# Two layers: linear recurrence with gated MLP, then latent attention with routing

A Trainium2 kernel in Tile, and a series of changes to it. Each change is traced through the code, then its result is given.

The kernel keeps 4096 tokens in SBUF as eight chunks of 512 and runs a recurrent layer with a GELU feed-forward part, then a latent-attention layer with a router. The attention loop covers 64 units, eight per chunk. Two consecutive units share one query group, whose `qg` tile gets its lower 64 partitions from `query_lat` and its upper 64 from the DMAs of `query_move`. TensorE fills PSUM tiles from `ps_m1` (five slots) and `ps_sc` (three slots), ScalarE and VectorE evacuate them, GpSimd takes part of the elementwise work and SyncE issues most of the loop's DMAs. Groups, keys and value products are prepared a few iterations ahead or behind, in tags with one to six slots, and Tile derives the semaphores and slot releases from the order in which the code touches each tile.

## The inputs

The reference program's inputs, by name, type and shape:

~~~text
L0_attn_x: float32 [16, 256, 256]
L0_attn_nu_log: float32 [32]
L0_attn_theta_log: float32 [32]
L0_attn_B_re: float32 [32, 256]
L0_attn_B_im: float32 [32, 256]
L0_attn_C_re: float32 [256, 32]
L0_attn_C_im: float32 [256, 32]
L0_attn_D: float32 [256]
L0_ffn_proj1: float32 [1024, 256]
L0_ffn_proj1_bias: float32 [1024]
L0_ffn_proj2: float32 [256, 1024]
L0_ffn_proj2_bias: float32 [256]
L0_ffn_gate_w: float32 [256, 8]
L1_attn_Wq: float32 [256, 3072]
L1_attn_Wkv_a: float32 [256, 128]
L1_attn_kv_norm_w: float32 [64]
L1_attn_Wkv_b: float32 [64, 4096]
L1_attn_Wo: float32 [2048, 256]
L1_ffn_base_w: float32 [256, 256]
L1_ffn_base_b: float32 [256]
L1_ffn_router_w: float32 [8, 256]
L1_ffn_router_b: float32 [8]
L1_ffn_lora_A: float32 [8, 256, 16]
L1_ffn_lora_B: float32 [8, 16, 256]
~~~

## The kernel

This version passes the check below. Parts that the changes do not touch are left out, as marked.

~~~python
import math
from contextlib import ExitStack
import numpy as np
import concourse.bass as bass
import concourse.tile as tile
from concourse import mybir
from concourse.masks import make_causal_mask, make_identity
from concourse._compat import with_exitstack
F32 = mybir.dt.float32
I32 = mybir.dt.int32
AF = mybir.ActivationFunctionType
ALU = mybir.AluOpType
AX = mybir.AxisListType
PSUM = bass.MemoryType.PSUM
P = 128
B, S, D = 16, 256, 256
NTOK = B * S
CH = 512
NCH = NTOK // CH
TPC = CH // P
NST = 32
FF = 1024
NFC = FF // P
NH = 16
NPAIR = NH // 2
NOPE, ROPE, VD, KVL = 128, 64, 128, 64
HR = ROPE // 2
NE, LR = 8, 16
LN_EPS = 1e-5
RMS_EPS = 1.1920928955078125e-07
LORA_SCALE = 32.0 / 16.0
BIG = 1e30
NWARM = 8
MAGIC = 12582912.0
@with_exitstack
def tile_two_layers(ctx: ExitStack, tc: tile.TileContext, d: dict, out: bass.AP):
    nc = tc.nc
    class InOrder:
        def __init__(self, engine):
            self.engine, self.last = engine, None
        def __getattr__(self, name):
            def call(*args, **kw):
                r = getattr(self.engine, name)(*args, **kw)
                if self.last is not None:
                    tc.add_manual_dep(
# ... lines 46 to 55 left out
        def __init__(self):
            self.todo, self.done, self.marks = [], 0, {}
        def mark(self, name):
            self.marks[name] = self.done + len(self.todo)
# ... lines 60 to 76 left out
    const = ctx.enter_context(tc.tile_pool(name="const", bufs=1))
    xpool = ctx.enter_context(tc.tile_pool(name="xres", bufs=1))
    w1 = ctx.enter_context(tc.tile_pool(name="w1", bufs=1))
    x_dram = d["x"].rearrange("b s d -> (b s) d")
    out_dram = out.rearrange("b s d -> (b s) d")
    X = []
    for ch in range(NCH):
        xt = xpool.tile([P, TPC, D], F32, tag=f"x{ch}", name=f"x{ch}")
        X.append(xt)
    def load_x(ch, e=nc.sync):
        e.dma_start(
            X[ch], x_dram[ch * CH : (ch + 1) * CH, :].rearrange("(j p) e -> p j e", p=P)
        )
    ident = const.tile([P, P], F32, tag="ident", name="ident")
    make_identity(nc, ident)
    mhalf = const.tile([P, TPC], F32, tag="mhalf", name="mhalf")
    nc.gpsimd.memset(mhalf, -0.5)
    phalf = const.tile([P, 1], F32, tag="phalf", name="phalf")
    nc.gpsimd.memset(phalf, 0.5)
    halfpi = const.tile([P, 1], F32, tag="halfpi", name="halfpi")
    nc.gpsimd.memset(halfpi, math.pi / 2)
    rot_q = const.tile([P, 2, S], F32, tag="rot_q", name="rot_q")
    kmask = const.tile([P, 32], F32, tag="kmask", name="kmask")
    rope_k = const.tile([P, 3, TPC, HR], F32, tag="rope_k", name="rope_k")
    desc = const.tile([P, TPC, NE], F32, tag="desc", name="desc")
    wlat = w1.tile([P, 2, NH, KVL], F32, tag="wlat", name="wlat")
    wrope = w1.tile([P, 2, NH // 4, 2, 4, HR], F32, tag="wrope", name="wrope")
    wkva = w1.tile([P, 2, P], F32, tag="wkva", name="wkva")
    wout = w1.tile([P, NPAIR, D], F32, tag="wout", name="wout")
    wmid = w1.tile([P, 2, P + NE], F32, tag="wmid", name="wmid")
    wbase = w1.tile([P, 2, D], F32, tag="wbase", name="wbase")
    wlb = w1.tile([P, D], F32, tag="wlb", name="wlb")
    bb_bc = w1.tile([P, D], F32, tag="bb_bc", name="bb_bc")
    rb_bc = w1.tile([P, NE], F32, tag="rb_bc", name="rb_bc")
    kvw_bc = w1.tile([P, KVL], F32, tag="kvw_bc", name="kvw_bc")
# ... lines 112 to 134 left out
    def layer_norm(pool, src, dst, tag, v=nc.vector, g=nc.gpsimd, between=None):
        st = pool.tile([P, TPC, 6], F32, tag="ln_st", name=f"st_{tag}")
        mv = pool.tile([P, TPC, 2], F32, tag="ln_mv", name=f"mv_{tag}")
        ve = pool.tile([P, TPC], F32, tag="ln_ve", name=f"ve_{tag}")
        rs = pool.tile([P, TPC], F32, tag="ln_rs", name=f"rs_{tag}")
# ... lines 140 to 152 left out
    def transpose_rows(psum, ptag, src, dst, tag, a=nc.scalar, v=nc.vector):
        for c in range(2):
            ps = psum.tile([P, CH], F32, tag=ptag, name=f"tp_{tag}_{c}")
# ... lines 156 to 163 left out
    def bc(ap, n):
        return ap.unsqueeze(1).to_broadcast([ap.shape[0], n, ap.shape[1]])
    def bc_in(ap, n):
        return ap.unsqueeze(2).to_broadcast([ap.shape[0], ap.shape[1], n])
    sm1 = ctx.enter_context(tc.tile_pool(name="sm1", bufs=2))
    x1 = ctx.enter_context(tc.tile_pool(name="x1", bufs=2))
    ak = ctx.enter_context(tc.tile_pool(name="ak1", bufs=2))
    qm = ctx.enter_context(tc.tile_pool(name="qm1", bufs=2))
    qr = ctx.enter_context(tc.tile_pool(name="qr1", bufs=1))
    qp = ctx.enter_context(tc.tile_pool(name="q1", bufs=2))
# ... lines 174 to 178 left out
    def m1(name, shape):
        return place["pool"].tile(shape, F32, tag=place["tag"], name=name)
# ... lines 181 to 185 left out
    def norm_begin(ch, ve=ve, gp=gp):
        k = chunks[ch]
        st = sm1.tile([P, TPC, 6], F32, tag="ln_st", name=f"st_1_{ch}")
        k.mv = sm1.tile([P, TPC, 2], F32, tag="ln_mv", name=f"mv_1_{ch}")
        v = sm1.tile([P, TPC], F32, tag="ln_ve", name=f"ve_1_{ch}")
        k.rs = sm1.tile([P, TPC], F32, tag="ln_rs", name=f"rs_1_{ch}")
        for j in range(TPC):
            ve.bn_stats(st[:, j, :], X[ch][:, j, :])
        for j in range(TPC):
            ve.bn_aggr(k.mv[:, j, :], st[:, j, :])
        ve.tensor_scalar(v, k.mv[:, :, 1], LN_EPS, None, ALU.add)
        gp.tensor_tensor(k.rs, v, mhalf, ALU.pow)
    def norm_end(ch):
        k = chunks[ch]
        k.xn = x1.tile([P, TPC, D], F32, tag="xn", name=f"xn1_{ch}", bufs=1)
        for j in range(TPC):
            ve.tensor_scalar(
                k.xn[:, j, :], X[ch][:, j, :], k.mv[:, j, 0:1], k.rs[:, j : j + 1],
                ALU.subtract, ALU.mult,
            )
    def transpose_chunk(ch):
        k = chunks[ch]
        k.xnT = x1.tile([P, 2, CH], F32, tag="xnT", name=f"xnT1_{ch}")
        for c in range(2):
            ps = m1(f"tp_1_{ch}_{c}", [P, CH])
            for j in range(TPC):
                pe.transpose(ps[:, j * P : (j + 1) * P], k.xn[:, j, c * P : (c + 1) * P], ident)
            ac.copy(k.xnT[:, c, :], ps)
    def kv_begin(ch):
        k = chunks[ch]
        k.pkv = pkv = m1(f"pkv_{ch}", [P, TPC, P])
        for j in range(TPC):
            for c in range(2):
                pe.matmul(
                    pkv[:, j, :], k.xnT[:, c, j * P : (j + 1) * P], wkva[:, c, :],
                    start=(c == 0), stop=(c == 1),
                )
        k.row = ak.tile([P, TPC, P], F32, tag="row", name=f"row_{ch}")
        k.tmp = tmp = ak.tile([P, 3, TPC, KVL], F32, tag="tmp", name=f"tmp_{ch}", bufs=1)
        sq, ra, rb = tmp[:, 0], tmp[:, 1], tmp[:, 2]
        ss = sm1.tile([P, TPC], F32, tag="ss", name=f"ss_{ch}")
        k.rk = sm1.tile([P, TPC], F32, tag="rk", name=f"rk_{ch}")
        ac.activation(sq, pkv[:, :, 0:KVL], AF.Square)
        x1_ = pkv[:, :, KVL : KVL + HR]
        x2_ = pkv[:, :, KVL + HR : P]
        ve.tensor_tensor(ra[:, :, 0:HR], x1_, rope_k[:, 0], ALU.mult)
        ve.tensor_tensor(ra[:, :, HR:ROPE], x2_, rope_k[:, 0], ALU.mult)
        ve.tensor_tensor(rb[:, :, 0:HR], x2_, rope_k[:, 1], ALU.mult)
        ve.tensor_tensor(rb[:, :, HR:ROPE], x1_, rope_k[:, 2], ALU.mult)
        ve.tensor_reduce(ss, sq, AX.X, ALU.add)
        ve.tensor_scalar(ss, ss, 1.0 / KVL, RMS_EPS, ALU.mult, ALU.add)
        gp.tensor_tensor(k.rk, ss, mhalf, ALU.pow)
        gp.tensor_tensor(k.row[:, :, KVL:P], ra, rb, ALU.add)
    def kv_end(ch):
        k = chunks[ch]
        sq = k.tmp[:, 0]
        ve.tensor_tensor(sq, k.pkv[:, :, 0:KVL], bc_in(k.rk, KVL), ALU.mult)
        ve.tensor_tensor(k.row[:, :, 0:KVL], sq, bc(kvw_bc, TPC), ALU.mult)
    def key_chunk(ch):
        k = chunks[ch]
        pk = m1(f"pk_{ch}", [P, CH])
        for j in range(TPC):
            pe.transpose(pk[:, j * P : (j + 1) * P], k.row[:, j, :], ident)
        k.kT = ak.tile([P, CH], F32, tag="kT", name=f"kT_{ch}")
        ac.copy(k.kT, pk)
    def router_chunk(ch):
        k = chunks[ch]
        lg = sm1.tile([P, TPC, NE], F32, tag="lg", name=f"lg_{ch}")
        mid = ak.tile([P, TPC, P], F32, tag="tmp", name=f"mid_{ch}", bufs=1)
# ... lines 255 to 267 left out
        def t3(name):
            return sm1.tile([P, TPC, NE], F32, tag=name, name=f"{name}_{ch}")
        def t2(name):
            return sm1.tile([P, TPC], F32, tag=name, name=f"{name}_{ch}")
# ... lines 272 to 282 left out
        def exps(m):
            ve.tensor_tensor(ex, lg, bc_in(m, NE), ALU.subtract)
            ac.activation(ex, ex, AF.Exp)
# ... lines 286 to 300 left out
    G = 4
    NG = NH // G
    NQ = S // 32
    SCALE = 1.0 / math.sqrt(NOPE + ROPE)
# ... lines 305 to 307 left out
    def query_mm(n, t):
        q = groups[n]
        ch, g = divmod(n, NG)
        k = chunks[ch]
        if t == 0:
            q.qg = qp.tile([P, CH // 32, G, 32], F32, tag="qg", name=f"qg_{n}")
            q.rot = qr.tile([P, 2, CH], F32, tag="qrot", name=f"qrot_{n}")
            q.mul, q.ps = [None, None], [None] * 4
        q.ps[t] = ps = m1(f"pq_{n}_{t}", [P, CH])
        for c in range(2):
            if t < 2:
                w = wrope[:, c, g, t, :, :].rearrange("p h f -> p (h f)")
            else:
                h0 = g * G + 2 * (t - 2)
                w = wlat[:, c, h0 : h0 + 2, :]
            pe.matmul(ps, w, k.xnT[:, c, :], start=(c == 0), stop=(c == 1))
    def query_mul(n, t):
        q = groups[n]
        q.mul[t] = m = qm.tile([P, 2, CH], F32, tag="qmul", name=f"qmul_{n}_{t}")
        for r in range(2):
            ve.tensor_tensor(
                m[:, r, :].rearrange("p (b s) -> p b s", b=2),
                q.ps[t].rearrange("p (b s) -> p b s", b=2),
                bc(rot_q[:, r, :], 2), ALU.mult,
            )
    def query_lat(n, t):
        q = groups[n]
        for hh in range(2):
            ac.mul(
                q.qg[0:64, :, 2 * (t - 2) + hh, :],
                q.ps[t][64 * hh : 64 * hh + 64, :].rearrange("p (a q) -> p a q", q=32), SCALE,
            )
    def query_rot(n):
        q = groups[n]
        m0, m1_ = q.mul
        gp.tensor_tensor(q.rot[:, 0, :], m0[:, 0, :], m1_[:, 1, :], ALU.subtract)
        gp.tensor_tensor(q.rot[:, 1, :], m1_[:, 0, :], m0[:, 1, :], ALU.add)
    def query_move(n):
        q = groups[n]
        for r in range(2):
            for h in range(G):
                sp.dma_start(
                    q.qg[64 + 32 * r : 96 + 32 * r, :, h, :],
                    q.rot[32 * h : 32 * h + 32, r, :].rearrange("p (a q) -> p a q", q=32),
                )
    with ExitStack() as l0:
        w0 = l0.enter_context(tc.tile_pool(name="w0", bufs=1))
        sm = l0.enter_context(tc.tile_pool(name="sm0", bufs=3))
        a2 = l0.enter_context(tc.tile_pool(name="a0", bufs=2))
        hpool = l0.enter_context(tc.tile_pool(name="h0", bufs=10))
        banks_r = l0.enter_context(tc.tile_pool(name="ps0r", bufs=1, space=PSUM))
        banks_f = l0.enter_context(tc.tile_pool(name="ps0f", bufs=1, space=PSUM))
        def bank_of(shape, tag, name):
            pool = banks_f if tag[0] == "f" else banks_r
            return pool.tile(shape, F32, tag=tag, name=name)
        class Ring:
            def __init__(self, *names):
                self.names, self.n = names, 0
            def tile(self, shape, dtype, tag, name):
                self.n += 1
                return bank_of(shape, self.names[(self.n - 1) % len(self.names)], name)
        FIRST = 3
# ... lines 370 to 372 left out
        wraw = [qm.tile([P, NH, ROPE], F32, tag="qmul", name=f"wraw{c}") for c in range(2)]
        p1T = w0.tile([P, 2, FF], F32, tag="p1T", name="p1T")
        p2T = w0.tile([P, NFC, D], F32, tag="p2T", name="p2T")
        b1 = w0.tile([P, NFC], F32, tag="b1", name="b1")
        b2_bc = w0.tile([P, D], F32, tag="b2_bc", name="b2_bc")
        d_bc = w0.tile([P, D], F32, tag="d_bc", name="d_bc")
        bst = w0.tile([P, D], F32, tag="bst", name="bst")
        cst = w0.tile([P, D], F32, tag="cst", name="cst")
        sgn = w0.tile([P, 3], F32, tag="sgn", name="sgn")
        par = w0.tile([P, 2], F32, tag="par", name="par")
# ... lines 383 to 386 left out
        def load_p1(e, f0, f1):
            e.dma_start(p1T[:, :, f0:f1], p1d[:, :, f0:f1])
# ... lines 389 to 406 left out
        def norm0(ch, between=None):
            xn = a2.tile([P, TPC, D], F32, tag="xn", name=f"xn0_{ch}")
            layer_norm(sm, X[ch], xn, f"0_{ch}", v0, g0, between)
            return xn
        def turn0(ch, xn):
            xnT = a2.tile([P, 2, CH], F32, tag="xnT", name=f"xnT0_{ch}")
# ... lines 413 to 421 left out
        def exp_of(x, n, tag):
            t = [w0.tile([P, n], F32, tag=f"e{tag}{i}", name=f"e{tag}{i}") for i in range(5)]
            ki = w0.tile([P, n], I32, tag=f"e{tag}k", name=f"e{tag}k")
# ... lines 425 to 442 left out
        def tiny(name, n=1):
            return w0.tile([P, n], F32, tag=name, name=name)
# ... lines 445 to 477 left out
        bT = w0.tile([P, 2, 2 * NST], F32, tag="bT", name="bT")
        bsc = w0.tile([P, D], F32, tag="bsc", name="bsc")
        pv.tensor_scalar(bsc[0 : 2 * NST, :], bst[0 : 2 * NST, :], gs[0 : 2 * NST], None, ALU.mult)
        later.mark("gain")
        rot = w0.tile([P, 8, 2], F32, tag="rot", name="rot")
# ... lines 483 to 500 left out
        ct = w0.tile([P, S], F32, tag="ct", name="ct")
        stb = w0.tile([P, S], F32, tag="stb", name="stb")
        dtmp = w0.tile([P, 2, S // 2], F32, tag="dtmp", name="dtmp")
# ... lines 504 to 516 left out
        sns = w0.tile([P, S], F32, tag="sns", name="sns")
        pv.tensor_scalar(sns, stb, sgn[:, 1:2], -1.0, ALU.mult, ALU.mult)
        decay = w0.tile([P, S], F32, tag="decay", name="decay")
# ... lines 520 to 522 left out
        def turn_b():
            psb = ps_mm.tile([P, 2, 2 * NST], F32, tag="mm", name="psb")
# ... lines 525 to 529 left out
        csc = w0.tile([P, D], F32, tag="csc", name="csc")
        pv.tensor_scalar(csc, cst, sgn[:, 1:2], None, ALU.mult)
        HG = 4
        folds = {}
        def fold_load(g):
            hs = slice(g * HG, (g + 1) * HG)
            big = qp.tile([P, 2, HG, D], F32, tag="qg", name=f"wqn_wo{g}")
            small = qm.tile([P, 2, HG, KVL], F32, tag="qmul", name=f"wkb_wvb{g}")
# ... lines 538 to 545 left out
        def fold_keys(g, ring, v):
            wqn, wo, wkb, wvb = folds[g]
            hs = slice(g * HG, (g + 1) * HG)
            psq = ring.tile([P, 2, HG // 2, 2, KVL], F32, tag="mm", name=f"psq{g}")
# ... lines 550 to 556 left out
        def fold_values(g, ring, a):
            wqn, wo, wkb, wvb = folds[g]
            prs = slice(g * HG // 2, (g + 1) * HG // 2)
            pso = ring.tile([P, HG // 2, D], F32, tag="mm", name=f"pso{g}")
# ... lines 561 to 566 left out
        def fold_heads(g):
            fold_load(g)
            fold_keys(g, ps_mm, nc.vector)
            fold_values(g, ps_mm, nc.scalar)
        def hidden(ch, xnT, hT, n=NFC):
            for fc in range(len(hT), len(hT) + n):
                ph = ps_mm.tile([P, CH], F32, tag="mm", name=f"ph_{ch}_{fc}")
                for c in range(2):
                    pe.matmul(
                        ph, p1T[:, c, fc * P : (fc + 1) * P], xnT[:, c, :],
                        start=(c == 0), stop=(c == 1),
                    )
                ht = hpool.tile([P, CH], F32, tag="hT", name=f"hT_{ch}_{fc}")
                a0.activation(ht, ph, AF.Gelu, bias=b1[:, fc : fc + 1])
                hT.append(ht)
            return hT
# ... lines 583 to 589 left out
        def recur_mm(ch, xnT, ring):
            pb = ring.tile([P, S], F32, tag="mm", name=f"pb_{ch}")
            for c in range(2):
                for b in range(2):
                    pe.matmul(
                        pb[64 * b : 64 * b + 64, :], bT[:, c, :],
                        xnT[:, c, b * S : (b + 1) * S], start=(c == 0), stop=(c == 1),
                    )
            return pb
        def recur_in(ch, pb):
            v = a2.tile([P, S], F32, tag="v", name=f"v_{ch}")
            w = a2.tile([P, S], F32, tag="w", name=f"w_{ch}")
            v0.tensor_tensor(v, pb, ct, ALU.mult)
            swapped(w, pb)
            return v, w
        def recur_scan(ch, v, w, ve, ge):
            ge.tensor_tensor(v, v, w, ALU.add)
            g = a2.tile([P, S], F32, tag="g", name=f"g_{ch}")
            ve.tensor_tensor_scan(g, decay, v, 0.0, ALU.mult, ALU.add)
            return g
        def recur_out(ch, g, w, ve, ge):
            swapped(w, g)
            h = a2.tile([P, S], F32, tag="hs", name=f"hs_{ch}")
            ve.tensor_tensor(h, g, ct, ALU.mult)
            ge.tensor_tensor(h, h, w, ALU.subtract)
            return h
        def recur(ch, xnT):
            v, w = recur_in(ch, recur_mm(ch, xnT, ps_mm))
            g = recur_scan(ch, v, w, nc.vector, nc.gpsimd)
            return recur_out(ch, g, w, nc.vector, nc.gpsimd)
        def mix_mm(ch, jp, hT, e):
            pf = ps_f.tile([P, 2, D], F32, tag="pf", name=f"pf_{ch}_{jp}")
# ... lines 622 to 630 left out
        def mix(ch, jp, hT, silu=True, v=nc.vector, a=nc.scalar):
            pf = mix_mm(ch, jp, hT, pe)
            zf = a2.tile([P, 2, D], F32, tag="zf", name=f"zf_{ch}_{jp}", bufs=3)
            v.tensor_tensor(zf, pf, bc(b2_bc, 2), ALU.add)
            if ch and silu:
                a.activation(zf, zf, AF.Silu)
            return zf
        def direct(ch, xn, g=nc.gpsimd):
            t = a2.tile([P, TPC, D], F32, tag="dx", name=f"dx_{ch}")
            dx = [t[:, 2 * b : 2 * b + 2, :] for b in range(2)]
            for b in range(2):
                g.tensor_tensor(dx[b], xn[:, 2 * b : 2 * b + 2, :], bc(d_bc, 2), ALU.mult)
            return dx if ch < FIRST or ch == NCH - 1 else t
        def outs(ch, h, dx, v=nc.vector, ring=ps_y):
            py = [
                ring.tile([P, 2, D], F32, tag="py", name=f"py_{ch}_{b}") for b in range(2)
            ]
            for j2 in range(2):
                for b in range(2):
                    rows = slice(64 * b, 64 * b + 64)
                    pe.matmul(
                        py[b][:, j2, :], h[rows, j2 * P : (j2 + 1) * P], csc[rows, :],
                        start=True, stop=True,
                    )
            for b in range(2):
                v.tensor_tensor(dx[b], py[b], dx[b], ALU.add)
        def finish0(ch, jp, dx, zf, e=nc.gpsimd):
            js = slice(2 * jp, 2 * jp + 2)
            e.tensor_tensor(dx[jp], dx[jp], zf, ALU.mult)
            e.tensor_tensor(X[ch][:, js, :], X[ch][:, js, :], dx[jp], ALU.add)
        FH, DH = FF // 2, D // 2
# ... lines 662 to 665 left out
        def a1(r, c):
            return p1T[:, c, FH * r : FH * (r + 1)]
        def b2(k, n):
            return p2T[:, 4 * k : 4 * k + 4, DH * n : DH * (n + 1)]
        def fast_weights1():
            w12 = x1.tile([P, 2, FH], F32, tag="xnT", name="w12")
            w56 = x1.tile([P, 2, FH], F32, tag="xn", name="w56", bufs=1)
            fw.w = {1: w12[:, 0], 2: w12[:, 1], 5: w56[:, 0], 6: w56[:, 1]}
            fw.w[7] = ak.tile([P, FH], F32, tag="kT", name="w7")
# ... lines 675 to 681 left out
            x36 = ak.tile([P, 2, S], F32, tag="row", name="x36")
            x417 = ak.tile([P, 3, S], F32, tag="tmp", name="x417", bufs=1)
            fw.x = {3: x36[:, 0], 4: x417[:, 0], 1: x417[:, 1]}
            fw.x6 = [x36[:, 1], w0.tile([P, S], F32, tag="bst", name="x6")]
            fw.x7 = [x417[:, 2], w0.tile([P, S], F32, tag="bsc", name="x7")]
            misc = qr.tile([P, 2, CH], F32, tag="qrot", name="misc")
            fw.f = misc[:, 0, :].rearrange("p (i s) -> p i s", i=2)
            fw.db = misc[:, 1, 0:DH]
        def fast_weights2():
            t12 = x1.tile([P, 2, 4, DH], F32, tag="xnT", name="t12")
            fw.t = {1: t12[:, 0], 2: t12[:, 1]}
            fw.t[3] = ak.tile([P, 4, DH], F32, tag="row", name="t3")
            fw.t[4] = ak.tile([P, 4, DH], F32, tag="kT", name="t4")
# ... lines 695 to 719 left out
        def hid_a(t, xnT):
# ... lines 721 to 728 left out
            c4 = hpool.tile([P, 2, S], F32, tag="hT", name=f"c4_{t}")
# ... lines 730 to 734 left out
        def gelu(q, k, a, src):
            for ii in range(2):
                fc = 4 * k + 2 * q.h + ii
                a0.activation(a[:, ii, :], src[:, ii, :], AF.Gelu, bias=b1[:, fc : fc + 1])
        def hid_c(t):
# ... lines 740 to 742 left out
            for n, key in ((0, (1, 0)), (1, (0, 1))):
                q.a[key] = a = hpool.tile([P, 2, S], F32, tag="hT", name=f"a{key[0]}{key[1]}_{t}")
                gelu(q, key[1], a, q.r[n])
        def hid_e(t):
# ... lines 747 to 749 left out
            q.a[1, 1] = hpool.tile([P, 2, S], F32, tag="hT", name=f"a11_{t}")
# ... lines 751 to 753 left out
        def sums(t, part=3):
            q = steps[t]
            a = q.a
            if part & 2:
                q.s = {n: hpool.tile([P, 2, S], F32, tag="hT", name=f"s{n}_{t}") for n in (1, 2)}
# ... lines 759 to 761 left out
            if part & 1:
                g0.tensor_tensor(q.s[2], q.s[1], a[0, 0], ALU.subtract)
        def sum4(t):
            q = steps[t]
            g0.tensor_tensor(q.a[0, 1], q.a[0, 1], q.s[2], ALU.subtract)
            q.s[4] = q.a[0, 1]
        def out_bank(ch, n):
            return bank_of([P, 2, 2, DH], f"f{n}", f"f{n}_{ch}")
        def prod(q, bank, z, left, right, first=False):
            for ii in range(2):
                for j2 in range(2):
                    pe.matmul(
                        bank[:, z, j2, :], left[:, ii, j2 * P : (j2 + 1) * P],
                        right[:, 2 * q.h + ii, :],
                        start=first and q.h == 0 and ii == 0 and j2 == 0,
                        stop=q.h == 1 and ii == 1, skip_group_check=True,
                    )
        outs_of = {}
# ... lines 780 to 799 left out
        def zf_early(ch):
            o, f = Out(), outs_of[ch]
            o.dx = [fw.dx[ch][:, 2 * b : 2 * b + 2, :] for b in range(2)]
            o.z = [
                a2.tile([P, 2, D], F32, tag="zf", name=f"zf_{ch}_{t}", bufs=3) for t in range(2)
            ]
            o.u = w0.tile([P, 2, DH], F32, tag="dtmp", name=f"u_{ch}")
            o.u3 = w0.tile([P, 2, DH], F32, tag="stb", name=f"u3_{ch}")
            o.p5 = w0.tile([P, 2, DH], F32, tag="cst", name=f"p5_{ch}")
# ... lines 809 to 812 left out
        def zf_mid(ch, o):
            f = outs_of[ch]
            v0.tensor_tensor(o.u, o.u, f[3][:, 0], ALU.add)
            v0.tensor_tensor(o.u3, o.u, f[2][:, 1], ALU.add)
            v0.tensor_tensor(o.z[1][:, :, 0:DH], o.u3, f[1][:, 0], ALU.subtract)
        def zf_late(ch, o, e):
            e.tensor_tensor(o.u, o.u, o.p5, ALU.add)
            e.tensor_tensor(o.z[1][:, :, DH:D], o.u3, o.p5, ALU.add)
        def zf_last(ch, o):
            f = outs_of[ch]
            v0.tensor_tensor(o.z[0][:, :, DH:D], o.u, f[3][:, 1], ALU.add)
        X_RING = Ring("x")
        XF_RING = Ring("x", "f3")
        class Norm:
            pass
        def norm_stats(ch):
            n = Norm()
            st = sm.tile([P, TPC, 6], F32, tag="ln_st", name=f"st_0_{ch}")
            mv = sm.tile([P, TPC, 2], F32, tag="ln_mv", name=f"mv_0_{ch}")
            ve = sm.tile([P, TPC], F32, tag="ln_ve", name=f"ve_0_{ch}")
            n.rs = sm.tile([P, TPC], F32, tag="ln_rs", name=f"rs_0_{ch}")
            n.nm = w0.tile([P, TPC], F32, tag="nm0", name=f"nm_0_{ch}")
# ... lines 835 to 839 left out
            v0.tensor_scalar(n.nm, mv[:, :, 0], -1.0, None, ALU.mult)
            g0.tensor_tensor(n.rs, ve, mhalf, ALU.pow)
            return n
        def norm_rows(ch, n):
            xn = a2.tile([P, TPC, D], F32, tag="xn", name=f"xn0_{ch}")
            for j in range(TPC):
                a0.activation(xn[:, j, :], X[ch][:, j, :], AF.Identity, bias=n.nm[:, j : j + 1])
                a0.activation(xn[:, j, :], xn[:, j, :], AF.Copy, scale=n.rs[:, j : j + 1])
            return xn
        def middle(ch, xn, xnT, norm2, fill, out1):
            t = 2 * ch
# ... lines 851 to 855 left out
            xn2 = norm_rows(ch + 1, norm2)
            out_a(t - 1) if prev else fill.write(8)
            v, w = recur_in(ch, recur_mm(ch, xnT, X_RING))
            hid_c(t)
            out_b(t - 1) if prev else fill.write(4)
            g = recur_scan(ch, v, w, v0, g0)
            if prev:
                sum4(t - 1)
                finish0(ch - 2, 1, out1.dx, out1.z[1], g0)
            fw.dx[ch] = dx = direct(ch, xn, g0)
            xnT2 = a2.tile([P, 2, CH], F32, tag="xnT", name=f"xnT0_{ch + 1}")
            def turn_half(c):
                ps = X_RING.tile([P, CH], F32, tag="mm", name=f"tp_0_{ch + 1}_{c}")
                for j in range(TPC):
                    pe.transpose(
                        ps[:, j * P : (j + 1) * P], xn2[:, j, c * P : (c + 1) * P], ident
                    )
                a0.copy(xnT2[:, c, :], ps)
                return ps
            ps = turn_half(0)
# ... lines 876 to 882 left out
            else:
                fill.write()
                o = out1
                o.z.append(a2.tile([P, 2, D], F32, tag="zf", name=f"zf_{ch - 1}_1", bufs=3))
                v0.tensor_tensor(o.z[1], o.pf, bc(b2_bc, 2), ALU.add)
                outs(ch - 1, o.h, o.dx, v0)
            t += 1
            if prev:
                zf_late(ch - 1, o, g0)
            sums(t - 1, 2)
            hid_a(t, xnT)
            ps = turn_half(1)
            if prev:
                zf_last(ch - 1, o)
            for z in o.z:
                a0.activation(z, z, AF.Silu)
            out_a(t - 1)
            h = recur_out(ch, g, w, v0, g0)
            sums(t - 1, 1)
            if more:
# ... lines 903 to 905 left out
            sum4(t - 1)
            norm3 = norm_stats(ch + 2) if more else None
            outs(ch, h, [dx[:, 2 * b : 2 * b + 2, :] for b in range(2)], v0, XF_RING)
            finish0(ch - 1, 0, o.dx, o.z[0], g0)
            hid_e(t)
            out_c(t - 1)
            return xn2, xnT2, norm3, o
        def start():
            xn = a2.tile([P, TPC, D], F32, tag="xn", name="xn0_0")
            xnT = a2.tile([P, 2, CH], F32, tag="xnT", name="xnT0_0")
            st = sm.tile([P, TPC, 6], F32, tag="ln_st", name="st_0_0")
            mv = sm.tile([P, TPC, 2], F32, tag="ln_mv", name="mv_0_0")
            ve = sm.tile([P, TPC], F32, tag="ln_ve", name="ve_0_0")
            rs = sm.tile([P, TPC], F32, tag="ln_rs", name="rs_0_0")
            hT = [hpool.tile([P, CH], F32, tag="hT", name=f"hT_0_{fc}") for fc in range(NFC)]
            X0 = X[0]
            def warm():
                ps = ps_mm.tile([P, CH], F32, tag="mm", name="warm")
                for z in range(NWARM):
                    pe.matmul(ps[:, 0:P], ident, ident, start=True, stop=True)
            def stats(js):
# ... lines 927 to 929 left out
                if js[-1] % 2:
                    z = slice(js[-1] - 1, js[-1] + 1)
                    v0.tensor_scalar(ve[:, z], mv[:, z, 1], LN_EPS, None, ALU.add)
                    g0.tensor_tensor(rs[:, z], ve[:, z], mhalf[:, z], ALU.pow)
            def apply(js):
                for j in js:
                    v0.tensor_scalar(
                        xn[:, j, :], X0[:, j, :], mv[:, j, 0:1], rs[:, j : j + 1],
                        ALU.subtract, ALU.mult,
                    )
            def turn(js):
                ps = ps_mm.tile([P, 2, 2 * P], F32, tag="mm", name=f"tp_0_0_{js[0]}")
                for c in range(2):
                    for j2, j in enumerate(js):
                        pe.transpose(
                            ps[:, c, j2 * P : (j2 + 1) * P], xn[:, j, c * P : (c + 1) * P], ident
                        )
                return ps
            def keep(js, ps):
                v0.tensor_copy(xnT[:, :, js[0] * P : (js[1] + 1) * P], ps)
            def hide(js, f0, f1):
                z = slice(js[0] * P, (js[1] + 1) * P)
                for fc in range(f0, f1):
                    ph = ps_mm.tile([P, 2 * P], F32, tag="mm", name=f"ph_0_{fc}_{js[0]}")
                    for c in range(2):
# ... lines 955 to 957 left out
                        )
                    a0.activation(hT[fc][:, z], ph, AF.Gelu, bias=b1[:, fc : fc + 1])
            warm()
            stats((0, 1))
# ... lines 962 to 978 left out
            later.write()
            return xn, xnT, hT, xn2, xnT2
        xn, xnT, hT, xn2, xnT2 = start()
        spread_rope(wraw, g0)
        zf = [mix(0, jp, hT) for jp in range(2)]
        turn_b()
        dx = direct(0, xn, g0)
        xn3 = norm0(2)
        hT = hidden(1, xnT2, [])
        for z in zf:
            a0.activation(z, z, AF.Silu)
        g = recur(0, xnT)
        fold_heads(0)
        h1 = recur(1, xnT2)
        fold_heads(1)
        z1 = mix(1, 0, hT)
        outs(0, g, dx)
        for jp in range(2):
            finish0(0, jp, dx, zf[jp])
        xnT = turn0(2, xn3)
        z1 = [z1, mix(1, 1, hT)]
        dx = direct(1, xn2)
        outs(1, h1, dx)
        for jp in range(2):
            finish0(1, jp, dx, z1[jp])
        hT = hidden(2, xnT, [])
        xn = norm0(3)
        out1 = Out()
        out1.h = recur(2, xnT)
        for n in range(2, NH // HG):
            fold_heads(n)
        xnT = turn0(3, xn)
        out1.z = [mix(2, 0, hT, False)]
        out1.dx = direct(2, xn3)
        fast_weights1()
        fast_weights2()
# ... lines 1015 to 1019 left out
        for ch in range(FIRST, NCH - 1):
            xn, xnT, norm2, o = middle(ch, xn, xnT, norm2, fill, o)
        ch = NCH - 1
        place.update(pool=ps_mm, tag="mm")
        norm_begin(0, v0, g0)
        t = 2 * ch - 1
        sums(t)
# ... lines 1027 to 1031 left out
        sum4(t)
        finish0(ch - 2, 1, o.dx, o.z[1], g0)
        z6 = zf_early(ch - 1)
        hidden(ch, xnT, hT, 1)
        out_c(t)
        zf_mid(ch - 1, z6)
        norm_end(0)
        zf_late(ch - 1, z6, v0)
        zf_last(ch - 1, z6)
        hidden(ch, xnT, hT, 3)
        norm_begin(1)
        transpose_chunk(0)
        dx = direct(ch, xn, g0)
        v, w = recur_in(ch, recur_mm(ch, xnT, ps_mm))
        g0.tensor_tensor(v, v, w, ALU.add)
        kv_begin(0)
        for z in z6.z:
            a0.activation(z, z, AF.Silu)
        g = a2.tile([P, S], F32, tag="g", name=f"g_{ch}")
        v0.tensor_tensor_scan(g, decay, v, 0.0, ALU.mult, ALU.add)
        kv_end(0)
        h = recur_out(ch, g, w, v0, g0)
        zf = mix(ch, 0, hT, v=v0, a=a0)
        router_chunk(0)
        key_chunk(0)
        outs(ch, h, dx, v0)
# ... lines 1058 to 1061 left out
        finish0(ch, 0, dx, zf, g0)
        query_rot(0)
        query_move(0)
        for jp in range(2):
            finish0(ch - 1, jp, z6.dx, z6.z[jp], v0)
        zf = mix(ch, 1, hT, v=v0, a=a0)
# ... lines 1068 to 1072 left out
        norm_end(1)
# ... lines 1074 to 1077 left out
        finish0(ch, 1, dx, zf, g0)
# ... lines 1079 to 1081 left out
    place.update(
        pool=ctx.enter_context(tc.tile_pool(name="ps_m1", bufs=5, space=PSUM)), tag="m1"
    )
    ps_sc = ctx.enter_context(tc.tile_pool(name="ps_sc", bufs=3, space=PSUM))
    a2 = ctx.enter_context(tc.tile_pool(name="a1", bufs=2))
    pp = ctx.enter_context(tc.tile_pool(name="p1", bufs=2))
    fix = ctx.enter_context(tc.tile_pool(name="fix1", bufs=1))
    dp = ctx.enter_context(tc.tile_pool(name="far1", bufs=3, space=bass.MemoryType.DRAM))
    def mid_chunk(ch):
# ... lines 1091 to 1094 left out
        k.mT = a2.tile([P, CH], F32, tag="mT", name=f"mT_{ch}", bufs=1)
        ac.copy(k.mT, pmT)
    def gate_begin(ch, jp):
        k = chunks[ch]
        if jp == 0:
            k.g2 = a2.tile([P, TPC, D], F32, tag="g2", name=f"g2_{ch}")
        pg = m1(f"pg_{ch}_{jp}", [P, 2, D])
        for j2 in range(2):
            cols = slice((2 * jp + j2) * P, (2 * jp + j2 + 1) * P)
            for c in range(2):
                pe.matmul(
# ... lines 1106 to 1109 left out
        k.h = a2.tile([P, 2, D], F32, tag="h", name=f"h_{ch}_{jp}", bufs=1)
        ve.scalar_tensor_tensor(k.h, pg, 0.5, bc(bb_bc, 2), ALU.mult, ALU.add)
        ac.activation(k.g2[:, 2 * jp : 2 * jp + 2, :], k.h, AF.Tanh)
    def gate_end(ch, jp):
        k = chunks[ch]
        g = k.g2[:, 2 * jp : 2 * jp + 2, :]
        ve.scalar_tensor_tensor(g, g, 1.0, k.h, ALU.add, ALU.mult)
    PACK = (((7, 0), (6, 256)), ((5, 0), (4, 192), (3, 384)), ((2, 0), (1, 96), (0, 192)))
    WID = [P if a < 4 else S for a in range(NQ)]
    OFF = [sum(WID[:a]) for a in range(NQ)]
# ... lines 1120 to 1125 left out
    NPR = 2
    prs = [fix.tile([P, sum(WID)], F32, tag=f"pr{n}", name=f"pr{n}") for n in range(NPR)]
# ... lines 1128 to 1139 left out
    def score_pack(u, pi):
        k, b, pack = chunks[u.ch], u.b, PACK[pi]
        if pi == 0:
            u.nm = sm1.tile([P, NQ], F32, tag="nm", name=f"nm_{u.n}", bufs=3)
            u.sr = sm1.tile([P, NQ], F32, tag="sr", name=f"sr_{u.n}", bufs=3)
        qg = groups[u.i // 2].qg
        sc = ps_sc.tile([P, CH], F32, tag="sc", name=f"sc_{u.n}_{pi}")
# ... lines 1147 to 1155 left out
        if ends[0] - 32 + step * n <= CH:
            diag = sc[:, ends[0] - 32 : ends[0] - 32 + step * n].rearrange("p (n s) -> p n s", n=n)[:, :, 0:32]
        else:
            diag = sc[:, ends[0] - step : ends[-1]].rearrange("p (n s) -> p n s", n=n)[:, :, step - 32 : step]
        ve.tensor_tensor(diag, diag, bc(kmask, n), ALU.add)
# ... lines 1161 to 1170 left out
    def normalise(u, packs):
        blocks = [a for pi in packs for a, _ in PACK[pi]]
        lo, hi = min(blocks), max(blocks) + 1
        ve.reciprocal(u.sr[:, lo:hi], u.sr[:, lo:hi])
        for a in blocks:
            v = u.pr[:, OFF[a] : OFF[a] + 32 * (a + 1)]
            gp.tensor_scalar(v, v, u.sr[:, a : a + 1], 1.0, ALU.mult, ALU.mult)
    THIRDS = ((0, 0), (4, 0), (4, 4))
    def turn(u, z):
        if z == 1:
            u.turned = pp.tile([P, 4, 3, P], F32, tag="turned", name=f"turned_{u.n}", bufs=2)
        a0, k0 = THIRDS[z]
        o, w = OFF[a0], WID[a0]
        ve.transpose(
            u.turned[:, :, z, :].rearrange("p k (a q) -> p a k q", q=32),
            u.pr[:, o : o + 4 * w].rearrange("p (a k s) -> p a k s", a=4, s=32)[
                :, :, k0 : k0 + 4, :
            ],
        )
    def send(u):
        u.far = dp.tile([4, 32, G, 3, P], F32, tag="far", name=f"far_{u.n}", bufs=3)
        for h in range(G):
            sp.dma_start(
                u.far[:, :, h, :, :].rearrange("k s z q -> s k z q"),
                u.turned[32 * h : 32 * h + 32, :, :, :],
            )
    def new_pT(u):
        u.pT = pp.tile([P, G, 3, P], F32, tag="pT", name=f"pT_{u.n}", bufs=4)
    def fetch(u):
        new_pT(u)
        sp.dma_start(u.pT, u.far.rearrange("k s h z q -> (k s) h z q"))
    def turn_here(u, z):
        if z == 1:
            new_pT(u)
        a0, k0 = THIRDS[z]
        pt = m1(f"pt_{u.n}_{z}", [P, CH])
        for y in range(4):
            o = OFF[a0] + y * WID[a0] + 32 * k0
            pe.transpose(pt[:, y * P : (y + 1) * P], u.pr[:, o : o + P], ident)
        for y, e in ((0, ac.copy), (2, ve.tensor_copy)):
            e(
                u.pT[:, :, z, 32 * y : 32 * y + 64].rearrange("p h (a q) -> p a h q", q=32),
                pt[:, y * P : (y + 2) * P].rearrange("p (a h q) -> p a h q", a=2, h=G),
            )
    def values(u, e=None):
        k, b = chunks[u.ch], u.b
        av = m1(f"av_{u.n}", [P, 2, S])
        for p2 in range(2):
            for kb in range(2):
                for hh in range(2):
                    h = 2 * p2 + hh
                    pe.matmul(
                        av[64 * hh : 64 * hh + 64, p2, P * kb : S].rearrange(
                            "p (z s) -> p z s", s=P
                        ),
                        k.row[:, 2 * b + kb, 0:KVL],
                        u.pT[:, h, 2:3, :] if kb else u.pT[:, h, 0:2, :],
                        start=(kb == 0), stop=(kb == 1),
                    )
        if b == 0:
            k.attT.append(a2.tile([P, 2, CH], F32, tag="attT", name=f"attT_{u.n}", bufs=6))
        (e or ac.copy)(k.attT[u.g][:, :, b * S : (b + 1) * S], av)
    def finish_mm(ch, j, p0, p1):
        k = chunks[ch]
        if p0 == 0:
            if ch == NCH - 1 and j < 3:
                k.po[j] = ps_sc.tile([P, CH], F32, tag="sc", name=f"po_{ch}_{j}")
            else:
                k.po[j] = m1(f"po_{ch}_{j}", [P, CH])
        for p in range(p0, p1):
            pe.matmul(
                k.po[j][:, 0:D], k.attT[p // 2][:, p % 2, j * P : (j + 1) * P], wout[:, p, :],
                start=(p == 0), stop=(p == NPAIR - 1),
            )
    def finish_out(ch, j, last=False):
        k = chunks[ch]
        tag, bufs = (("o", 2), ("o", 2), ("h", 1), ("tmp", 1))[j if last else 0]
        o = a2.tile([P, D], F32, tag=tag, name=f"o_{ch}_{j}", bufs=bufs)
        ve.tensor_tensor(o, k.po[j][:, 0:D], k.g2[:, j, :], ALU.mult)
        (ve if last else gp).tensor_tensor(o, o, X[ch][:, j, :], ALU.add)
        t0 = ch * CH + j * P
        (sp if last else gp).dma_start(out_dram[t0 : t0 + P, :], o)
    PER = 2 * NG
    LAST = NCH * PER
    FINISH = (3, 4, 5, 7)
    units = [Unit(i) for i in range(LAST)]
    for i in range(LAST):
        ch, r = divmod(i, PER)
        odd = i % 2 == 1
        u, w = units[i], units[i - 1] if i else None
        here = w is not None and w.i >= LAST - 2
        n = (i + 3) // 2 if odd else (i + 2) // 2
        n = n if n < len(groups) else None
        more = ch + 1 < NCH
        last = ch - 1 if ch and r in FINISH else None
        if 2 <= i:
            fetch(units[i - 2])
        score_pack(u, 0)
        if w:
# ... lines 1270 to 1272 left out
        if r == 2:
            gate_end(ch, 1)
            if more and ch:
                norm_end(ch + 1)
        if r == 5 and more:
            kv_end(ch + 1)
        if w:
            for z in (1, 2):
                turn_here(w, z) if here else turn(w, z)
        if r == 0:
            mid_chunk(ch)
        if r == 7 and more:
            key_chunk(ch + 1)
        if n is not None:
            query_mm(n, 0 if odd else 3)
            if not odd:
                query_lat(n, 3)
        score_pack(u, 1)
        if odd and n is not None:
            query_mm(n, 1)
            query_mul(n, 0)
        if w:
            if here:
                turn_here(w, 0)
            else:
                turn(w, 0)
                send(w)
        if not odd:
            if n is not None:
                query_move(n)
            if i >= 4:
                values(units[i - 4])
                values(units[i - 3])
        score_pack(u, 2)
        normalise(u, (0, 1))
        if odd and n is not None:
            query_mm(n, 2)
            query_mul(n, 1)
            query_rot(n)
            query_lat(n, 2)
        if r < 2:
            gate_begin(ch, r)
        if r == 0 and more and ch:
            norm_begin(ch + 1)
        if r == 2 and more:
            transpose_chunk(ch + 1)
        if r == 4 and more:
            kv_begin(ch + 1)
        if r == 6 and more:
            router_chunk(ch + 1)
        if last is not None:
            j = FINISH.index(r)
            finish_mm(last, j, 0, NPAIR)
            finish_out(last, j)
    ch = NCH - 1
    u0, u1 = units[LAST - 2], units[LAST - 1]
    normalise(u1, (2,))
    turn_here(u1, 1)
    turn_here(u1, 2)
    values(units[LAST - 4])
    values(units[LAST - 3], ve.tensor_copy)
    values(u0)
    turn_here(u1, 0)
    for j in range(TPC):
        finish_mm(ch, j, 0, 6)
    values(u1, ve.tensor_copy)
    for j in range(TPC):
        finish_mm(ch, j, 6, NPAIR)
        finish_out(ch, j, last=True)
def _layout(v):
    def deint(w):
        return w[..., 0::2], w[..., 1::2]
    cat = np.concatenate
    a = {"x": v["L0_attn_x"]}
    a["par"] = np.stack([np.tile(v["L0_attn_nu_log"], 4), np.tile(v["L0_attn_theta_log"], 4)], 1)
# ... lines 1348 to 1388 left out
    a["rope_k"] = np.tile(rk, (1, TPC * P // S, 1, 1)).transpose(2, 0, 1, 3)
    a["desc"] = np.broadcast_to(np.arange(NE, 0, -1, dtype=f4), (P, TPC, NE))
    return {n: np.ascontiguousarray(z) for n, z in a.items()}
def kernel(**inputs):
# ... lines 1393 to 1397 left out
    for name, a in laid.items():
        arrays[f"in_{name}_dram"] = a
        args[name] = nc.dram_tensor(
            f"in_{name}_dram", a.shape, mybir.dt.from_np(a.dtype), kind="ExternalInput"
        ).ap()
    out = nc.dram_tensor("out_0_dram", (B, S, D), F32, kind="ExternalOutput").ap()
# ... lines 1404 to 1408 left out
~~~

## The check

Each version is built for the chip and then run in the instruction-level simulator with its race detector on. The run must end, and the outputs must be finite and agree with the reference within bounds. A version can fail by a data race (a PSUM bank conflict among them), a semaphore race, a deadlock, NaN or inf, wrong values, a read of memory that it has not written, or a refusal by the build. The simulator fills memory that was never written with NaN and refuses most reads of bytes that still belong to an earlier tile. Tile gives a tile its slot at its first write; tiles of one tag take their slots in the order in which the code first writes them, while other ready work may be reordered; a deadlock over slots is found when the kernel is built.

## Change 1, to the kernel above

~~~diff
--- before.py
+++ after.py
@@ -1276,6 +1276,10 @@
                 norm_end(ch + 1)
         if r == 5 and more:
             kv_end(ch + 1)
+        if i == LAST - 1:
+            finish_mm(last, 3, 0, NPAIR)
+            finish_out(last, 3)
+            last = None
         if w:
             for z in (1, 2):
                 turn_here(w, z) if here else turn(w, z)
@@ -1291,6 +1295,8 @@
         if odd and n is not None:
             query_mm(n, 1)
             query_mul(n, 0)
+        if i == 2:
+            query_move(n)
         if w:
             if here:
                 turn_here(w, 0)
@@ -1298,7 +1304,7 @@
                 turn(w, 0)
                 send(w)
         if not odd:
-            if n is not None:
+            if n is not None and i != 2:
                 query_move(n)
             if i >= 4:
                 values(units[i - 4])
@@ -1327,14 +1333,16 @@
     ch = NCH - 1
     u0, u1 = units[LAST - 2], units[LAST - 1]
     normalise(u1, (2,))
+    finish_mm(ch, 0, 0, 4)
+    values(units[LAST - 4])
+    finish_mm(ch, 1, 0, 4)
     turn_here(u1, 1)
     turn_here(u1, 2)
-    values(units[LAST - 4])
     values(units[LAST - 3], ve.tensor_copy)
     values(u0)
     turn_here(u1, 0)
     for j in range(TPC):
-        finish_mm(ch, j, 0, 6)
+        finish_mm(ch, j, 4 if j < 2 else 0, 6)
     values(u1, ve.tensor_copy)
     for j in range(TPC):
         finish_mm(ch, j, 6, NPAIR)
~~~

The change issues `finish_mm` and `finish_out` for `last` earlier in iteration `LAST - 1`, moves the `i == 2` `query_move` ahead of `send`, and starts two final `po` accumulations earlier in the tail. Two things are to be checked: whether the `m1` and `sc` slots are freed in the new order of first writes, and whether `attT[0]` and `attT[1]` are complete before `finish_mm(ch, 0, 0, 4)` reads them.

`m1` has 5 slots. From iteration 63 its first writes are `po` of chunk 6, three `pt` of unit 62, `av` of unit 60, two `pt` of unit 63, `av` of units 61 and 62, the last `pt`, `po[3]` of chunk 7 and `av` of unit 63. Each is read by the copies of its own function, or by the adjacent `finish_out(last, 3)`, before the next is written. Only `po[3]` spans another first write, so two slots are held. In `sc`, `po[0]`, `po[1]` and `po[2]` follow the three packs of unit 63, held in a name local to `score_pack`. Three tiles take three slots, one bank each, and `start=(p == 0)` occurs once per tile.

`values` runs for `units[i - 4]` and `units[i - 3]` on even `i`: units 56 and 57 in iteration 60, 58 and 59 in iteration 62. They fill `attT[0]` and `attT[1]`. The early calls take `p` 0 to 3, hence `p // 2` of 0 and 1, and Tile orders them behind those copies. `p` 4 and 5 follow units 60 and 61. The moved `query_move(2)` still follows `query_rot(2)` and the first write of `qg` of group 2, both in iteration 1.

Verdict: it passes the check.

Result: the version passed the check.

## Change 2, on top of change 1

~~~diff
--- before.py
+++ after.py
@@ -1276,10 +1276,6 @@
                 norm_end(ch + 1)
         if r == 5 and more:
             kv_end(ch + 1)
-        if i == LAST - 1:
-            finish_mm(last, 3, 0, NPAIR)
-            finish_out(last, 3)
-            last = None
         if w:
             for z in (1, 2):
                 turn_here(w, z) if here else turn(w, z)
~~~

The change removes the early block in iteration `LAST - 1`, so that `finish_mm(last, 3, 0, NPAIR)` and `finish_out(last, 3)` run from the general block that closes the iteration. Two things are to be checked: whether the `m1` slots are freed in the order in which `po`, `pt` and `av` are first written, and whether `attT` and `g2` of chunk `last` still hold their data at the later reads.

In iteration 63, `divmod` gives chunk 7 and `r` of 7, so `last` is 6 and `FINISH.index(r)` is 3. The `m1` first writes become three `pt` of unit 62, `po` of chunk 6, `av` of unit 60, two `pt` of unit 63, `av` of units 61 and 62, the last `pt`, `po[3]` of chunk 7 and `av` of unit 63. `finish_out(last, j)` reads its `po` on the next line, and the `pt` and `av` tiles are copied inside their own functions. Only `po[3]` is open when a later tile starts, which is two of 5 slots.

`attT` has `bufs=6`. Chunk 6 holds four tiles and chunk 7 two, first written by units 56 and 58. The seventh comes from `values(units[LAST - 4])`, which stands after the loop. Its copy therefore waits for the matmuls of `finish_mm(last, j, 0, NPAIR)` that read `attT[0]` of chunk 6, which stand before it in the code, so no circle forms. `g2` has `bufs=2`, one tile for chunk 6 and one for chunk 7, so `k.g2[:, j, :]` is intact.

Verdict: it passes the check.

Result: the version passed the check.

## Change 3, on top of change 1

~~~diff
--- before.py
+++ after.py
@@ -1304,7 +1304,7 @@
                 turn(w, 0)
                 send(w)
         if not odd:
-            if n is not None and i != 2:
+            if n is not None:
                 query_move(n)
             if i >= 4:
                 values(units[i - 4])
~~~

The change drops the `i != 2` condition from the later `query_move(n)`, so that iteration 2 issues it both before and after `turn(w, 0)` and `send(w)`. Two things are to be checked: whether `q.rot` of group 2 still holds the same values when the later call reads it, and whether all writes to `q.qg[64:128]` are ordered before `score_pack` reads that group.

`qrot` comes from `qr`, which has `bufs=1`. Iteration 1 has `n = (1 + 3) // 2`, so `query_rot(2)` fills the tile there. The next writer of that slot is `query_rot(3)` in iteration 3, where `n` is 3. Both calls of iteration 2 lie between the two and only read `q.rot`. The slot is released after all 16 reads, eight per call, so the second call copies exactly the values of the first.

Each call issues 8 DMAs, two values of `r` times four of `h`, covering `qg` partitions 64 to 127. The Trainium skill's page on DMA says that sharing a queue does not order two DMAs and that the completion semaphore does; Tile supplies those waits from the overlapping writes. Group 2 is first read by `score_pack` of unit 4, since `groups[u.i // 2]` gives 2, and both calls stand two iterations earlier in the code. The read waits for both sets, which carry equal bytes. `qg` of group 3 takes the slot of group 1 and leaves this tile alone.

Verdict: it passes the check.

Result: the version passed the check.

## Change 4, to the kernel above

~~~diff
--- before.py
+++ after.py
@@ -1298,7 +1298,7 @@
                 turn(w, 0)
                 send(w)
         if not odd:
-            if n is not None:
+            if n is not None and i != 2:
                 query_move(n)
             if i >= 4:
                 values(units[i - 4])
~~~

The change adds the condition `i != 2` to the `query_move(n)` call in the even-iteration block of the unit loop. Two things are to be checked: whether `qg` partitions 64 to 127 of every group are written before `score_pack` reads them, and whether the single `qrot` slot passes from group 2 to group 3 only after every needed read of `q.rot`.

On even `i`, `n` is `(i + 2) // 2`, so iteration 2 is the one that moves group 2, and iteration 4 already has `n` of 3. The new condition skips that call, leaving group 2 with none. `query_lat(2, 2)` in iteration 1 and `query_lat(2, 3)` in iteration 2 fill `q.qg[0:64, ...]` only. `qg` has 2 slots, so this tile sits where the tile of group 0 was, and partitions 64 to 127 still hold bytes of group 0.

In iteration 4, `score_pack(u, 0)` takes `groups[u.i // 2]`, which is group 2, and reads those partitions. They belong to the earlier tile. A chip would score the queries of group 2 with rotary parts of group 0.

`qrot` has one slot. `query_rot(2)` writes it in iteration 1 and `query_rot(3)` takes it over in iteration 3. With the eight reads of `query_move(2)` gone, nothing holds the slot, so the handover is legal in itself. The rotated values of group 2 are replaced without having been copied.

Verdict: it reads memory that it has not written, or goes out of bounds.

Result: the version read memory that it had not written, or went out of bounds.

~~~text
RuntimeError: Attempt to read data for sbuf tensor qg_2_2388 (id: 342) accessed memory that's potentially conflicting with
  - qg_0_2162 (line 313, id: 322)
~~~
